# A change to a kernel

A Trainium2 kernel in raw Bass. Each change is traced through the code before it is run; then its result is given, and at the end why.

## The inputs

The reference program's inputs, by name, type and shape:

~~~text
x: float32 [50000, 128]
src: int32 [25000]
dst: int32 [25000]
edge_attr_128: float32 [25000, 128]
edge_type_1001: int32 [25000]
edge_weight: float32 [25000]
L0_gnn_W_self: float32 [2, 128, 128]
L0_gnn_b_self: float32 [2, 128]
L0_gnn_W_neigh: float32 [2, 128, 128]
L0_gnn_b_neigh: float32 [2, 128]
L0_gnn_layer_bias: float32 [2, 128]
L0_gnn_W_agg: float32 [128, 128]
L0_gnn_b_agg: float32 [128]
L1_gnn_W_lin: float32 [128, 128]
L1_gnn_b_lin: float32 [128]
L1_gnn_W_msg: float32 [128, 128]
L1_gnn_b_msg: float32 [128]
L1_gnn_W_upd: float32 [256, 128]
L1_gnn_b_upd: float32 [128]
L2_gnn_W1: float32 [256, 256]
L2_gnn_b1: float32 [256]
L2_gnn_ln_g: float32 [256]
L2_gnn_ln_b: float32 [256]
L2_gnn_W2: float32 [256, 128]
L2_gnn_b2: float32 [128]
L3_gnn_rel_emb: float32 [1001, 128]
L3_gnn_W1: float32 [128, 128]
L3_gnn_W2: float32 [128, 128]
L3_gnn_ln1_g: float32 [128]
L3_gnn_ln1_b: float32 [128]
L3_gnn_ln2_g: float32 [128]
L3_gnn_ln2_b: float32 [128]
~~~

## The kernel

This version passes the check below. Parts that the changes do not touch are left out, as marked.

~~~python
from contextlib import ExitStack
import concourse.bass as bass
from concourse import mybir
F32 = mybir.dt.float32
F16 = mybir.dt.float16
BF16 = mybir.dt.bfloat16
I32 = mybir.dt.int32
U16 = mybir.dt.uint16
ALU = mybir.AluOpType
ACT = mybir.ActivationFunctionType
AX_X = mybir.AxisListType.X
PE_ENGINE = mybir.EngineType.PE
ACT_ENGINE = mybir.EngineType.Activation
POOL_ENGINE = mybir.EngineType.Pool
P = 128
D = 128
N = 50000
E = 25000
NREL = 1001
HID = 256
K = 4
ROWS = K * P
GROUPS = -(-N // ROWS)
LAST_NODES = (N - (GROUPS - 1) * ROWS) // K
XROWS = GROUPS * ROWS
TILES = -(-E // P)
FULL_PARTS = E // TILES
REST = E - FULL_PARTS * TILES
BATCHES = TILES // K
STEPS = GROUPS + TILES - 1
FOURS = -(-STEPS // K)
CHUNKS = 7
PARTS_AT = (0, 13, 25, 37, BATCHES)
# ... lines 34 to 44 stand in the diff
RECORD = {"dst": FIELDS + D, "src": FIELDS}
SRC, DST, WEIGHT, TYPE, EDGE, DKEY, SKEY = range(7)
SLOPE = 0.2
EPS = 1e-5
BOTH = 4
SETTLE = None
IN_RANGE = "the table is built on the chip from counts of tiles and groups, which bound it"
def pipeline(engine, n, unroll, stages):
    ahead = min(item[1] for item in stages if item)
    stages = [item and (item[0], item[1] - ahead) for item in stages]
    lag_max = max(item[1] for item in stages if item)
    def step(j, u):
        for item in stages:
            if item is SETTLE:
                engine.drain()
                continue
            stage, lag = item
            slot = (u - lag) % unroll
# ... lines 63 to 69 left out
    def held(i, q, slot):
        if not isinstance(i, int) or i < n:
            stage(i, q, slot)
# ... lines 73 to 75 left out
def program(nc, t, out):
    ctx = ExitStack()
    with ctx:
        def sb(name, shape, dt=F32):
            return ctx.enter_context(nc.sbuf_tensor(name, shape, dt))
        def sem(name):
            return ctx.enter_context(nc.semaphore(name))
        def dram(name, shape, dt=F32):
# ... lines 84 to 86 left out
        rec_d = {n: dram(f"records_by_{n}", (P * TILES, width), I32) for n, width in RECORD.items()}
# ... lines 88 to 91 left out
        rel_edge_d = dram("rel_of_edges", (P, TILES, D))
# ... lines 93 to 117 left out
        NB = BLN + D
        bias3 = sb("bias3", [P, NB], BF16)
        bmsg_k = sb("bmsg_k", [3 * K + 3, ROWS], BF16)
        b_hid = sb("b_hid", [P, HID])
        b_out = sb("b_out", [P, D])
        g3 = sb("g3", [P, 2, D])
        b3 = sb("b3", [P, 2, D])
        stat = sb("stat", [P, 3, K, 6])
        mv = sb("mv", [P, 3, 4, K, 2])
        shift = sb("shift", [P, 3, 4, K])
        rstd = sb("rstd", [P, 3, 4, K])
        vare = sb("vare", [P, 3, 4, K])
        negmean = sb("negmean", [P, 3, 4, K])
        neg_half = sb("neg_half", [P, K])
        pos_half = sb("pos_half", [P, 11])
        record = sb("record", [P, TILES, FIELDS], I32)
        place = {"src": sb("place_src", [P, TILES], I32)}
        sorted_by = {"dst": sb("sorted_by_dst", [P, TILES, FIELDS], I32)}
# ... lines 136 to 141 stand in the diff
        group_at = {"src": sb("group_at_src", [P, STEPS + 3])}
        pick0 = {"src": sb("pick0_src", [P, STEPS])}
        pick1 = {"src": sb("pick1_src", [TILES - P, STEPS])}
        early = -(-nc.sbuf_base // 64) * 64
        sorted_by["src"] = sb("sorted_by_src", [P, TILES, FIELDS], I32)
        keys_s = sb("keys_s", [P, TILES])
        keys_t0 = sb("keys_t0", [P, P])
        keys_t1 = sb("keys_t1", [TILES - P, P])
        base = -(-nc.sbuf_base // 64) * 64
        class Arena:
            def __init__(self, at):
                self.at = at
            def __call__(self, name, shape, dt=F32):
                size = {F32: 4, I32: 4, F16: 2, BF16: 2, U16: 2}[dt]
                for n in shape[1:]:
                    size *= n
                held = nc.alloc_sbuf_tensor_at(name, shape, dt, offset=self.at)
                self.at += -(-size // 64) * 64
                return held
        front = Arena(base)
        total_row = {n: front(f"total_row_{n}", [1, GROUPS]) for n in ("dst", "src")}
        total_col = {n: front(f"total_col_{n}", [GROUPS, 1]) for n in ("dst", "src")}
        end_row_i = front("end_row_i", [1, GROUPS], I32)
        end_row_f = front("end_row_f", [1, GROUPS])
        end_col_i = front("end_col_i", [GROUPS, 1], I32)
# ... lines 167 to 170 left out
        tab_i = front("tab_i", [1, 4, STEPS + 3], I32)
        place["dst"] = front("place_dst", [P, TILES], I32)
        group_at["dst"] = front("group_at_dst", [P, STEPS + 3])
        pick0["dst"] = front("pick0_dst", [P, STEPS])
        pick1["dst"] = front("pick1_dst", [TILES - P, STEPS])
# ... lines 176 to 184 left out
        front.at = turned
        linked = front("linked_row", [GROUPS, ROWS], BF16)
        front.at = turned
# ... lines 188 to 197 left out
        src_i = front("src_i", [P, TILES], I32)
        dst_i = front("dst_i", [P, TILES], I32)
        type_i = front("type_i", [P, TILES], I32)
        weight = front("weight", [P, TILES])
        key_i = front("key_i", [P, TILES], I32)
        part_i = front("part_i", [P, TILES], I32)
        bin_f = front("bin_f", [P, TILES])
        low_f = {n: front(f"low_{n}", [P, TILES]) for n in ("dst", "src")}
        member = front("member", [P, MEMBERS, GROUPS], BF16)
        pause = front("pause", [P, 100])
        row = front("row", [P, ROW_RING, K, FIELDS + D], I32)
        counts_at = front.at
        in_eight = front("in_eight", [P, 8, GROUPS])
        counted_to, front.at = front.at, counts_at
        count = front("count", [GROUPS, ROWS])
        front.at = counted_to
        ahead = front("ahead", [P, 8, GROUPS])
        in_all = front("in_all", [P, GROUPS])
        total = front("total", [GROUPS, P])
        spot = front("spot", [P, TILES])
        spot_i = front("spot_i", [P, 28], I32)
        spot_p = front("spot_p", [P, 28], I32)
        spot_t = front("spot_t", [P, 28], I32)
        found = front("found", [P, 2, K, GROUPS])
# ... lines 222 to 234 stand in the diff
                self.hit_at, self.evac_at, self.end = at, held.at - (1 + pair) * evacs * ROWS * 4, held.at
# ... lines 236 to 246 stand in the diff
        sums = node("sums", [P, 8, ROWS])
        overlaid = node.at
        inv3 = node("inv3", [3, 8, ROWS], BF16)
        xres = node("xres", [P, 4, K, D])
        node.at = overlaid
        inv_all = node("inv_all", [P, 8, ROWS])
        sums2 = node("sums2", [P, 4, ROWS])
        loaded_to = node.at
        xT = node("xT", [P, 4, ROWS])
        nT = node("nT", [P, 4, ROWS])
        res = node("res", [P, 4, K, D])
        xout = node("xout", [P, 4, K, D])
        shared = node.at
        x2T = node("x2T", [P, 2, ROWS])
        above = node("above", [P, 2, ROWS])
        below = node("below", [P, 2, ROWS])
        aff = node("aff", [P, 8, K, D])
        node.at = shared
# ... lines 265 to 311 left out
        s_tab4 = sem("s_tab4")
        s_tab5 = sem("s_tab5")
        s_stage = sem("s_stage")
        rel_got = [sem(f"rel_got{b}") for b in range(4)]
        rel_put = [sem(f"rel_put{b}") for b in range(4)]
        pool_step = sem("pool_step")
        sp_step = sem("sp_step")
        class Count:
            def __init__(self, semaphore, base):
                self.sem, self.base = semaphore, base
            def __call__(self, n):
                return self.sem, self.base + n
        WINDOWS = {"l0a": ("dst", SRC, t["x"], "weight"), "l0b": ("dst", SRC, x1_d, "weight"),
                   "l1": ("src", DST, xa_d, "plain"),
                   "l3a": ("dst", SRC, xc_d, "rel"), "l3b": ("dst", SRC, x5_d, "rel")}
        BUFFERS = {name: paired if name == "l0a" else single for name in WINDOWS}
        def edge_totals(name):
            w = BUFFERS[name]
# ... lines 330 to 339 stand in the diff
        PHASES = ("d0", "d1", "d2", "d3a", "d3b")
        def node_totals(phase):
            front, late_a, late_b = {"d0": (3, 0, 0), "d1": (3, 1, 0), "d2": (4, 1, 0),
                                     "d3a": (2, 1, 0), "d3b": (2, 1, 1)}[phase]
            used = {"d0": "tx xT add iv nT mm below act",
                    "d1": "root0 tx xT add iv nT mm act x2 y res var rstd norm",
                    "d2": "root0 tx xT nT mm res var rstd xb txb xbT hm hc hst root1 hrs hn th hT ob o res2 o2 root2 rstd2 norm",
                    "d3a": "root0 iv nT mm aggr var rstd unit scaled norm act",
                    "d3b": "iv nT mm unit scaled shifted res2 norm"}[phase].split()
            made = {name: GROUPS for name in used}
            if phase == "d3b":
                made.update({name: GROUPS + BOTH for name in ("aggr", "moments", "roots", "shifts")})
            for slot in range(8):
                made[f"in{slot}"] = 16 * front * len(range(slot, GROUPS, 8))
            for slot in range(4):
                n = 16 * len(range(slot, GROUPS, 4))
                made[f"ra{slot}"] = late_a * n
                made[f"rb{slot}"] = late_b * n
                made[f"st{slot}"] = n
            return made
        handles, reached = {}, {}
        def counts(kind, totals):
            made = {}
            for name, total in totals.items():
# ... lines 364 to 368 left out
                made[name] = Count(handles[key], reached[key])
                reached[key] += total
            return made
# ... lines 372 to 379 left out
        def sums_stored(engine, phase, group=None):
            w, s = BUFFERS[FEEDS[phase]], edge_s[FEEDS[phase]]
            if group is not None:
                engine.wait_ge(*s[f"st{group % w.evacs}"](16 * (1 + w.pair) * (group // w.evacs + 1)))
                return
            for slot in range(w.evacs):
                engine.wait_ge(*s[f"st{slot}"](16 * (1 + w.pair) * len(range(slot, GROUPS, w.evacs))))
        def groups_out(engine, phase, groups):
            engine.wait_ge(*edge_s[FEEDS[phase]]["out"]((1 + BUFFERS[FEEDS[phase]].pair) * groups))
# ... lines 389 to 413 left out
        SORTS = ("dst", "src")
# ... lines 415 to 418 left out
        def attr_parts(b):
# ... lines 420 to 422 left out
            parts = [(held[lo:hi, :, :], whole[lo:hi, k:k + K, :]) for lo, hi in ((0, P - 16), (P - 16, FULL_PARTS))]
# ... lines 424 to 437 left out
        def _(sp):
            def held(semaphore, value):
                sp.wait_ge(semaphore, value)
                sp.sem_inc(sp_step, 1)
            sp.wait_ge(s_cdve, 1)
            for part, ap in edge_parts("dst", dst_i):
# ... lines 444 to 447 left out
            for b in range(BATCHES):
# ... lines 449 to 464 left out
            reload(sp, "dst")
            def rows_by_group(name):
                return inv_d[name].rearrange("(g a) n -> g a n", a=3)
            for at, name in enumerate(("l0", "l3")):
                sp.wait_ge(s_parts, at + 1)
                sp.dma_start(rows_by_group(name), parts[name][:, :, :]).then_inc(s_partst, 16)
            sp.wait_ge(s_parts, 3)
            sp.dma_start(inv_d["l1"], inverse[:, :]).then_inc(s_partst, 16)
            sp.wait_ge(s_parts, 4)
            for i in range(3):
                sp.dma_start(linked_d.rearrange("(g a k) p -> g a (k p)", a=3, k=K)[:, i, :], linked[:, :]).then_inc(s_partst, 16)
            sp.wait_ge(s_partst, 96)
            sp.wait_ge(s_relst, 16)
            sp.wait_ge(s_sorted, 16)
            stage_end(sp)
            def edges(name, n):
                stage_begin(sp, n)
                s = edge_s[name]
                if WINDOWS[name][3] == "rel":
# ... lines 484 to 498 stand in the diff
                s = node_s[phase]
                sp.wait_ge(*edge_s[FEEDS[phase]]["step"](BUFFERS[FEEDS[phase]].free_below(loaded_to)))
                def fetch_rows(buf, table):
                    def fetch(i, slot, semaphore):
                        p = LAST_NODES if table.shape[0] == N and isinstance(i, int) and i == GROUPS - 1 else P
                        sp.dma_start(buf[0:p, slot, :, :], table[bass.ds(i * ROWS, p * K), :].rearrange("(p k) d -> p k d", k=K))\
                          .then_inc(semaphore, 16)
                    return fetch
                def fetch_block(buf, table, count):
                    def fetch(i, slot, semaphore):
                        sp.dma_start(buf[0:count, slot, :], table[bass.ds(i * count, count), :]).then_inc(semaphore, 16)
                    return fetch
                def fetch_row_to_all(buf, table):
                    def fetch(i, slot, semaphore):
                        sp.dma_start(buf[:, slot, :], table[bass.ds(i, 1), :].rearrange("a n -> (a n)").partition_broadcast(P))\
                          .then_inc(semaphore, 16)
                    return fetch
                KINDS = {"all": fetch_row_to_all, "rows": fetch_rows, "sums": lambda buf, table: fetch_block(buf, table, P),
                         "inv": lambda buf, table: fetch_block(buf, table, 3), "link": lambda buf, table: fetch_block(buf, table, 3 * K)}
                def load(i, q, slot):
# ... lines 519 to 525 left out
                    for kind, buf, table in front:
                        KINDS[kind](buf, table)(i, slot, s[f"in{slot}"].sem)
                def late_load(kind, buf, table, name, free):
                    def stage(i, q, slot):
                        if later(i, 4):
                            held(*s[free](i - 3))
                        KINDS[kind](buf, table)(i, slot % 4, s[f"{name}{slot % 4}"].sem)
# ... lines 533 to 538 left out
                pipeline(sp, GROUPS, 8, [(load, 0)] + [(late_load(*item[:-1]), item[-1]) for item in late] + [(store, lag)])
# ... lines 540 to 557 left out
        def _(pool):
            def held(semaphore, value):
                pool.wait_ge(semaphore, value)
                pool.sem_inc(pool_step, 1)
# ... lines 562 to 568 left out
            pool.affine_select(out=ident[:, :], in_=ident[:, :], compare_op=ALU.not_equal, fill=1.0, base=0,
                               pattern=[[-1, P]], channel_multiplier=1)
            pool.affine_select(out=below_p[:, :], in_=below_p[:, :], compare_op=ALU.is_ge, fill=1.0, base=0,
                               pattern=[[-1, P]], channel_multiplier=1)
            pool.affine_select(out=upto_p[:, :], in_=upto_p[:, :], compare_op=ALU.is_gt, fill=1.0, base=0,
                               pattern=[[-1, P]], channel_multiplier=1)
            pool.iota(node_of[:, :], pattern=[[1, K], [K, P]], base=0, channel_multiplier=0, allow_small_or_imprecise_dtypes=True)
            pool.iota(iota_t[:, :], pattern=[[1, STEPS + 3]], base=0, channel_multiplier=0, allow_small_or_imprecise_dtypes=True)
            pool.iota(iota_p[:, :], pattern=[[P, 2]], base=0, channel_multiplier=1, allow_small_or_imprecise_dtypes=True)
            pool.iota(iota_e[:, :], pattern=[[1, TILES]], base=0, channel_multiplier=TILES, allow_small_or_imprecise_dtypes=True)
            pool.drain().then_inc(s_const, 1)
            def scatter(name, rows):
                n = SORTS.index(name)
                for b in range(BATCHES):
                    if b >= 4:
                        held(s_scat[b % 4], base_of(n, b % 4) + 64 * (b // 4))
                    of = rows(b)
                    for k in range(b * K, b * K + K):
                        pool.indirect_dma_start(out=rec_d[name], out_offset=bass.IndirectOffsetOnAxis(ap=place[name][:, k:k + 1], axis=0),
                                                in_=of(k), in_offset=None)\
# ... lines 589 to 596 left out
                    pool.memset(pause[:, :], 0.0)
                    pool.drain()
                held(s_row[b % ROW_RING], rows_in(b))
                return lambda k: row[:, b % ROW_RING, k % K, :]
            def as_turned(b):
                if b == 0:
                    held(s_place, 14)
                held(*node_s["d0"]["tx"](2 * b + 1))
                return lambda k: record[:, k, :]
            def base_of(n, b):
                return n * 64 * len(range(b, BATCHES, 4))
            pool.wait_ge(s_rel_in, 16)
            pool.tensor_tensor(rel_sq[:, :, :], rel_in[:, :, :], rel_in[:, :, :], ALU.mult).then_inc(s_relsq, 1)
            pool.wait_ge(s_relss, 1)
            pool.tensor_tensor(rel_nm[:, :], rel_ss[:, :], pos_half[0:91, :], ALU.pow).then_inc(s_relnm, 1)
            scatter("dst", as_placed)
            stage_end(pool)
            def edges(name, n):
# ... lines 615 to 623 stand in the diff
                                skip_runtime_bounds_check_because=IN_RANGE)
                        held(s["step"].sem, free[j % 4] & 511)
# ... lines 626 to 634 stand in the diff
                held(*s[f"in{slot}"](48 * (q + 1)))
                pool.tensor_tensor(sums[:, slot, :], sums[:, slot, :], xT[:, slot % 4, :], ALU.add).then_inc(s["add"].sem, 1)
            def join(i, q, slot):
                s = node_s["d1"]
                held(*s["act"](i + 1))
                if later(i, 2):
                    held(*s["y"](i - 1))
                pool.tensor_tensor(x2T[:, slot % 2, :], above[:, slot % 2, :], below[:, slot % 2, :], ALU.subtract)\
                    .then_inc(s["x2"].sem, 1)
            def scale(phase, layer):
                s = node_s[phase]
                def stage(i, q, slot):
                    held(*s["unit"](i + 1))
                    pool.tensor_tensor(aff[:, slot, :, :], aff[:, slot, :, :],
                                       g3[:, layer:layer + 1, :].to_broadcast([P, K, D]), ALU.mult).then_inc(s["scaled"].sem, 1)
                return stage
            def power(phase, n, ready, done, shifted=True):
                s = node_s[phase]
# ... lines 653 to 671 left out
            def rel_rows(half):
# ... lines 673 to 675 left out
                for k in range(2 * (half % 2), 2 * (half % 2) + 2):
                    pool.indirect_dma_start(out=rel_get[:, b % 4, k, :], out_offset=None, in_=rel_d,
                                            in_offset=bass.IndirectOffsetOnAxis(ap=sorted_by["dst"][:, b * K + k, TYPE:TYPE + 1], axis=0))\
                        .then_inc(rel_got[b % 4], 16)
            def rel_store(b):
                held(rel_got[b % 4], 64 * (b // 4 + 1))
                pool.dma_start(rel_edge_d[:, b * K:(b + 1) * K, :], rel_get[:, b % 4, :, :]).then_inc(rel_put[b % 4], 16)
            def d2():
# ... lines 684 to 695 left out
                for b in range(4):
                    held(rel_put[b], 16 * len(range(b, BATCHES, 4)))
# ... lines 698 to 709 left out
            beside("d3a", ("scaled", "rstd"), lambda: pipeline(pool, GROUPS, 8, [(scale("d3a", 0), 8), (power("d3a", 0, "var", "rstd"), 6)]))
            edges("l3b", 5)
            pipeline(pool, GROUPS + BOTH, 8, [(up_to(GROUPS, scale("d3b", 1)), 8), (power_both, 6)])
# ... lines 713 to 716 left out
        def _(dve):
# ... lines 718 to 733 left out
            def members(name, nodes):
                dve.tensor_scalar(part_i[:, :], nodes[:, :], 9, None, ALU.arith_shift_right)
                dve.tensor_scalar(key_i[:, :], nodes[:, :], ROWS - 1, None, ALU.bitwise_and)
# ... lines 737 to 741 left out
                for c in range(4):
                    lo, n = K * PARTS_AT[c], K * (PARTS_AT[c + 1] - PARTS_AT[c])
                    at = member_at(name, lo)
                    if name == "src" and at < TILES:
                        dve.wait_ge(s_degree, at + n)
                    dve.tensor_tensor(member[:, at:at + n, :],
                                      iota_t[:, 0:GROUPS].rearrange("p (a b) -> p a b", a=1).to_broadcast([P, n, GROUPS]),
                                      bin_f[:, lo:lo + n].rearrange("p (k a) -> p k a", a=1).to_broadcast([P, n, GROUPS]), ALU.is_equal)\
# ... lines 750 to 766 left out
            def places(name):
# ... lines 768 to 781 left out
                for i in range(BATCHES):
                    j = i % CHUNKS
                    if i >= 2:
                        dve.wait_ge(s_moved, BATCHES * n + i - ((1, 3)[j] if j < 2 else 2) + 1)
# ... lines 786 to 791 left out
                    if j == CHUNKS - 1:
# ... lines 793 to 797 left out
                        dve.tensor_scalar(spot_p[:, :], spot_i[:, :], P - 1, None, ALU.bitwise_and)
# ... lines 799 to 806 left out
            def counts_of(name):
# ... lines 808 to 812 left out
                of = count[:, :].rearrange("g (k p) -> g k p", k=K)
                dve.tensor_tensor(of[:, 1:K, :], upto[:, 1:K, :], upto[:, 0:K - 1, :], ALU.subtract)
                dve.tensor_tensor(of[:, 0, 1:P], upto[:, 0, 1:P], upto[:, K - 1, 0:P - 1], ALU.subtract)
                dve.tensor_tensor(of[:, 0, 0:1], upto[:, 0, 0:1], upto[:, K - 1, P - 1:P], ALU.add)
# ... lines 817 to 833 left out
            def step_tables(name):
# ... lines 835 to 847 left out
                dve.tensor_scalar(past_ring[:, 0:BATCHES], iota_t[0:GROUPS, K - 1:K - 1 + TILES:K], end_col[:, 0:1], None, ALU.is_ge)
                dve.drain()
                dve.tensor_scalar(past[:, :], iota_t[0:GROUPS, :], end_col[:, 1:2], None, ALU.is_gt)
                dve.drain().then_inc(s_tab1, 1)
                dve.wait_ge(s_tab2, n + 1)
                dve.tensor_copy(group_at[name][:, :], ps[:, 7, 0:STEPS + 3])
                dve.tensor_tensor(ring_tab[name][:, 0:BATCHES], ps[0:1, 7, STEPS + 3:STEPS + 3 + BATCHES], iota_t[0:1, K:K + TILES:K], ALU.add)
                dve.drain()
                dve.tensor_tensor(tile_at[:, :], iota_t[:, :], group_at[name][:, :], ALU.subtract)
                dve.drain()
                dve.tensor_scalar(pick0[name][:, :], tile_at[:, 0:STEPS], iota_p[:, 0:1], None, ALU.is_equal)
                dve.tensor_scalar(pick1[name][:, :], tile_at[0:TILES - P, 0:STEPS], iota_p[0:TILES - P, 1:2], None, ALU.is_equal)
                dve.tensor_copy(tab_i[:, 0, :], tile_at[0:1, :])
                dve.tensor_copy(tab_i[:, 1, :], group_at[name][0:1, :])
                dve.drain()
                dve.tensor_scalar(tab_i[:, 2, :], tab_i[:, 0, :], RING - 1, None, ALU.bitwise_and)
                dve.tensor_scalar(tab_i[:, 3, :], tab_i[:, 0, :], 2, None, ALU.arith_shift_right)
                dve.tensor_scalar(wait_tab[name][:, :, 1], tab_i[:, 1, K - 1:STEPS + 3:K], 1, GROUPS, ALU.add, ALU.min)
                dve.drain()
                dve.tensor_scalar(wait_tab[name][:, :, 0], tab_i[:, 3, K - 1:STEPS + 3:K], 1, BATCHES, ALU.add, ALU.min)
                dve.tensor_copy(step_tab[name][:, :, 0:K], tab_i[:, 2, :].rearrange("a (q j) -> a q j", j=K))
# ... lines 869 to 874 stand in the diff
                dve.wait_ge(s_sorted, 16 * (n + 1))
                dve.tensor_copy(keys_s[:, :], sorted_by[name][:, :, (DKEY, SKEY)[n]].bitcast(F32)).then_inc(s_tab3, 1)
                dve.wait_ge(s_tab4, n + 1)
                dve.tensor_copy(keys_t0[:, :], ps[:, 6, 0:P])
                dve.tensor_copy(keys_t1[:, :], ps[0:TILES - P, 6, P:2 * P])
                dve.drain().then_inc(s_tab3, 1)
            def nodes_of_steps(name):
                n = SORTS.index(name)
                dve.wait_ge(s_tab5, n + 1)
                dve.scalar_tensor_tensor(out=node_at[name][:, :], in0=group_at[name][:, 0:STEPS], scalar=-float(ROWS), in1=ps[:, 7, 0:STEPS],
                                         op0=ALU.mult, op1=ALU.add)
                dve.drain()
            dve.wait_ge(s_dst, 32)
            members("dst", dst_i)
            records()
            dve.wait_ge(s_relsq, 1)
            dve.reduce_sum(rel_ss[:, :], rel_sq[:, :, :], axis=AX_X).then_inc(s_relss, 1)
            places("dst")
            dve.memset(zeros[:, :], 0.0)
            dve.memset(ones_bf[:, :], 1.0)
            dve.memset(past_ring[:, :], 0.0)
            for name in SORTS:
                dve.memset(ring_tab[name][:, :], 0)
# ... lines 898 to 903 stand in the diff
            dve.tensor_copy(w_c1[:, :], ps[:, 0, 0:D])
            dve.tensor_copy(w_c2[:, :], ps[:, 0, D:2 * D])
            dve.tensor_tensor(brow[:, 0, BUPD:BUPD + D], ps[0:1, 0, 2 * D:3 * D], brow_upd[:, :], ALU.add)
            dve.tensor_copy(brow[:, 0, BMSG:BMSG + D], ps[0:1, 0, 3 * D:4 * D])
            dve.drain()
            dve.tensor_tensor(brow[:, 0, :], brow[:, 0, :], brow[:, 1, :], ALU.add)
            dve.tensor_tensor(b_l0b[:, :], col3[:, 0:1], col3[:, 1:2], ALU.add)
            dve.drain()
            dve.tensor_tensor(brow[:, 0, :], brow[:, 0, :], brow[:, 2, :], ALU.add)
            dve.tensor_tensor(b_l0b[:, :], b_l0b[:, :], col3[:, 2:3], ALU.add)
            dve.drain()
            dve.tensor_scalar(b_below[:, :], b_l0b[:, :], -SLOPE, None, ALU.mult)
            for i in range(3):
                dve.tensor_copy(bparts[:, i, :], brow[:, i % 2, :])
                dve.drain()
                if i < 2:
                    dve.tensor_tensor(brow[:, (i + 1) % 2, :], brow[:, i % 2, :], bparts[:, i, :], ALU.subtract)
                    dve.drain()
# ... lines 922 to 926 left out
            dve.drain()
            dve.tensor_tensor(rel_in[:, :, :], rel_in[:, :, :],
                              rel_ss[:, :].rearrange("p (r a) -> p r a", a=1).to_broadcast([91, 11, D]), ALU.mult)\
               .then_inc(s_relok, 1)
            members("src", src_i)
            places("src")
            counts_of("dst")
            in_parts("l0", 1.0, 1.0)
            in_parts("l3", 0.0, 1.0)
            step_tables("src")
            counts_of("src")
            in_parts("l1", 0.0, 1.0)
            dve.tensor_scalar(linked[:, :], count[:, :], 1.0, None, ALU.min).then_inc(s_parts, 1)
            keys_of_tiles("dst")
            nodes_of_steps("dst")
            stage_end(dve)
            def edges(name, n):
                stage_begin(dve, n)
# ... lines 945 to 951 stand in the diff
                        if i >= HITS:
                            dve.wait_ge(*s["step"](i - HITS + 1))
                        dve.tensor_scalar(hit[:, i % HITS, :], node_of[:, :], node_at[by][:, i:i + 1], None, ALU.is_equal)\
                           .then_inc(s["hit"].sem, 1)
                    made[0] = max(made[0], min(upto, STEPS))
                def four(buf, b):
                    return buf[:, (b * K) % RING:(b * K) % RING + K, :]
                def upper(buf, b):
# ... lines 960 to 974 stand in the diff
                            at = (b * K + k) % RING
                            last = dve.scalar_tensor_tensor(out=got[:, at, :], in0=rel[:, b % 4, k, :], scalar=dot4[:, b % 2, k:k + 1],
                                                            in1=got[:, at, :], op0=ALU.mult, op1=ALU.add)
# ... lines 978 to 991 stand in the diff
            def row_stats(*items, behind=1):
                def rows(n, buf, given):
                    def stage(i, q, slot):
                        for there in given:
                            dve.wait_ge(*there(i + 1))
                        for k in range(K):
                            dve.bn_stats(stat[:, n, k, :], buf[:, slot % buf.shape[1], k, :])
                    return stage
                def halves(n):
                    def stage(i, q, slot):
                        for k in range(K):
                            dve.bn_aggr(mv[:, n, slot % 4, k, :], stat[:, n, k, :])
                    return stage
                def moments(n, done):
                    def stage(i, q, slot):
                        at = slot % 4
                        dve.tensor_scalar(negmean[:, n, at, :], mv[:, n, at, :, 0:1].rearrange("p k a -> p (k a)"), -1.0, None, ALU.mult)
                        dve.tensor_scalar(vare[:, n, at, :], mv[:, n, at, :, 1:2].rearrange("p k a -> p (k a)"), EPS, None, ALU.add)\
# ... lines 1010 to 1139 left out
        def _(act):
# ... lines 1141 to 1154 left out
            def edges(name, n):
                stage_begin(act, n)
                s = edge_s[name]
                by = WINDOWS[name][0]
                w = BUFFERS[name]
                halves = ((0, sum_d[name]), (1, sum_d["l2"]))[0:1 + w.pair]
# ... lines 1161 to 1166 left out
                for g in range(GROUPS):
                    slot = g % w.evacs
                    if g % 4 == 0:
                        _, done = nc.values_load_multi_w_load_instructions(
                            group_tab[by][0:1, g:g + 4], engines=[ACT_ENGINE], min_val=1, max_val=STEPS,
                            skip_runtime_bounds_check_because=IN_RANGE)
                    if g >= w.evacs:
                        act.wait_ge(*s[f"st{slot}"](16 * len(halves) * (g // w.evacs)))
# ... lines 1175 to 1182 left out
            def norm(phase, dest, done, free, rows=None, n=0, ready="rstd", behind=0):
                rows = res if rows is None else rows
                s = node_s[phase]
                ring = dest.shape[1]
                def stage(i, q, slot):
                    at = slot % 4
                    act.wait_ge(*s[ready](i + 1 + behind))
                    if later(i, ring):
                        if free:
                            act.wait_ge(*s[free](i - ring + 1))
                        else:
                            act.wait_ge(*s[f"st{at}"](16 * (2 * q + slot // 4)))
                    for k in range(K):
                        last = act.activation(dest[:, slot % ring, k, :], rows[:, slot % rows.shape[1], k, :], ACT.Identity,
                                              bias=shift[:, n, at, k:k + 1], scale=rstd[:, n, at, k:k + 1])
                    last.then_inc(s[done].sem, 1)
                return stage
            def moments(phase, norms, done):
                s = node_s[phase]
                def stage(i, q, slot):
                    at = slot % 4
                    act.wait_ge(*s["aggr"](i + 1))
                    act.activation(negmean[:, norms, at, :], mv[:, norms, at, :, 0], ACT.Copy, scale=-1.0)
# ... lines 1206 to 1214 left out
            def d0():
                s = node_s["d0"]
                def negative(i, q, slot):
# ... lines 1218 to 1220 left out
                    act.activation(below[:, slot % 2, :], ps[:, 4 + slot % 4, :], ACT.Relu, scale=-SLOPE).then_inc(s["below"].sem, 1)
                pipeline(act, GROUPS, 8, [(negative, 7), (copy_xT(s), 3)])
            def d1():
                s = node_s["d1"]
                def leaky(i, q, slot):
# ... lines 1226 to 1229 left out
                    act.activation(below[:, slot % 2, :], ps[:, 4 + slot % 2, :], ACT.Relu, bias=b_below[:, :], scale=-SLOPE)\
                       .then_inc(s["act"].sem, 1)
                pipeline(act, GROUPS, 8, [(leaky, 7), (copy_xT(s), 3), (norm("d1", xout, "norm", None), 13)])
            def d2():
# ... lines 1234 to 1239 left out
                def silu(i, q, slot):
# ... lines 1241 to 1243 left out
                    for h in range(2):
                        last = act.activation(hidT[:, slot % 2, h, :], ps[:, 6 + h, :], ACT.Silu, bias=ln_b[:, h:h + 1], scale=ln_g[:, h:h + 1])
# ... lines 1246 to 1281 left out
        def _(pe):
# ... lines 1283 to 1287 left out
            def moved(name):
                n = SORTS.index(name)
                for i in range(BATCHES):
                    pe.wait_ge(s_member, 4 * n + part_of(i) + 1)
                    h = i % CHUNKS % 2
                    last = pe.matmul(ps[:, 2 + h, 0:K * GROUPS], ident_bf[:, :], four_members(name, i), start=(i < 2),
                                     stop=(i >= BATCHES - 2), skip_group_check=True)
                    if i == BATCHES - 1:
# ... lines 1296 to 1312 left out
                for i in range(BATCHES):
                    pe.wait_ge(s_spot, BATCHES * n + i + 1)
# ... lines 1315 to 1344 left out
                pe.matmul(ps[:, 7, 0:STEPS], keys_t0[:, :], pick0[name][:, :], start=True, stop=False)
                pe.matmul(ps[:, 7, 0:STEPS], keys_t1[:, :], pick1[name][:, :], start=False, stop=True).then_inc(s_tab5, 1)
            pe.wait_ge(s_cdve, 3)
            moved("dst")
            step_tables("dst")
            pe.wait_ge(s_win, 16 * len(small_loads))
            pe.matmul(ps[:, 0, 0:D], w_linT[:, :], w_upd[:, 0, :], start=True, stop=True, skip_group_check=True)
            pe.matmul(ps[:, 0, D:2 * D], w_msgT[:, :], w_upd[:, 1, :], start=True, stop=True, skip_group_check=True)
            pe.matmul(ps[0:1, 0, 2 * D:3 * D], b_lin[:, :], w_upd[:, 0, :], start=True, stop=True, skip_group_check=True)
            pe.matmul(ps[0:1, 0, 3 * D:4 * D], b_msg[:, :], w_upd[:, 1, :], start=True, stop=True, skip_group_check=True).then_inc(s_comb, 1)
            moved("src")
            step_tables("src")
            counted(2 * TILES)
            keys_of_tiles("dst")
            nodes_of_steps("dst")
            pe.wait_ge(s_brow, 16 * (3 + 6 * K))
            stage_end(pe)
            def edges(name, n):
# ... lines 1363 to 1379 stand in the diff
                        for part in (w.got_hi[h][:, bass.ds(slot, 1), 1:2 * D:2], w.rest_hi[h][:, bass.ds(slot, 1), 1:2 * D:2],
                                     w.tail[h][:, bass.ds(slot, 1), 0:D]):
                            last = pe.matmul(into, part.rearrange("p a d -> p (a d)"), w.hit[:, i % w.hits, :], start=False, stop=False,
# ... lines 1383 to 1389 stand in the diff
                    pe.wait_ge(s["msg"].sem, ready & 63)
                    pe.wait_ge(s["zero"].sem, clear & 127)
# ... lines 1392 to 1398 stand in the diff
                    keys_of_tiles("src")
            def first(i):
                return isinstance(i, int) and i == 0
            def transposes(s, phase, front):
                def stage(i, q, slot):
                    if first(i):
                        groups_out(pe, phase, GROUPS - 2)
                    pe.wait_ge(*s[f"in{slot}"](16 * front * (q + 1)))
                    if later(i, 2):
                        pe.wait_ge(*s["xT"](i - 1))
                    for k in range(K):
                        last = pe.transpose(ps[:, 2 + slot % 2, k * P:(k + 1) * P], xin[:, slot, k, :], ident[:, :])
                    last.then_inc(s["tx"].sem, 1)
                return stage
            def spread(s, bank, front, phase=None):
                def stage(i, q, slot):
                    if phase and first(i):
                        groups_out(pe, phase, GROUPS)
# ... lines 1417 to 1421 left out
            def bias(bank, lo, n, width):
                pe.matmul(ps[:, bank, 0:ROWS], ones_bf[:, :],
                          bias3[:, lo:lo + width].rearrange("p (a d) -> p a d", a=1).to_broadcast([P, n, width]),
# ... lines 1425 to 1584 left out
~~~

## The check

Each version is built for the chip and then run in the instruction-level simulator with its race detector on. The run must end, and the outputs must be finite and agree with the reference within bounds. A version can fail by a data race, a semaphore race, a deadlock, NaN or inf, wrong values, a read of memory that it has not written, or a refusal by the build. The simulator fills memory that was never written with NaN and refuses most reads of bytes that still belong to an earlier tile.

## Change 1, to the kernel above

~~~diff
--- before.py
+++ after.py
@@ -34,11 +34,12 @@
 MEMBERS = TILES + K * PARTS_AT[2]
 NO_NODE = 60000.0
 BANKS = 4
-RING = 16
-HITS = 100
+RING = 32
+HITS = 84
+RING_PAIR = 16
 HITS_PAIR = 96
 EVAC_PAIR = 3
-NEED = 104 - RING
+NEED = 104
 EVAC = 4
 ROW_RING = 8
 FIELDS = 8
@@ -136,6 +137,7 @@
         node_at = {n: sb(f"node_at_{n}", [P, STEPS]) for n in ("dst", "src")}
         link3 = sb("link3", [3 * K + 3, 8, P], BF16)
         step_tab = {n: sb(f"step_tab_{n}", [1, FOURS, 2 * K], I32) for n in ("dst", "src")}
+        pair_tab = sb("pair_tab", [1, FOURS, 2 * K], I32)
         wait_tab = {n: sb(f"wait_tab_{n}", [1, FOURS, 2], I32) for n in ("dst", "src")}
         group_tab = {n: sb(f"group_tab_{n}", [1, 104], I32) for n in ("dst", "src")}
         ring_tab = {n: sb(f"ring_tab_{n}", [1, 56], I32) for n in ("dst", "src")}
@@ -222,13 +224,13 @@
         low_hit = front("low_hit", [P, 4, ROWS], BF16)
         parts = {n: front(f"parts_{n}", [GROUPS, 3, ROWS], BF16) for n in ("l0", "l3")}
         class Window:
-            def __init__(self, name, at, hits, evacs, pair):
+            def __init__(self, name, at, ring, hits, evacs, pair):
                 held = Arena(at)
-                self.hits, self.evacs, self.pair = hits, evacs, pair
+                self.ring, self.hits, self.evacs, self.pair = ring, hits, evacs, pair
                 self.hit = held(f"hit{name}", [P, hits, ROWS], BF16)
-                self.got = [held(f"got{name}{n}", [P, RING, D]) for n in range(1 + pair)]
-                self.rest = [held(f"rest{name}{n}", [P, RING, D]) for n in range(1 + pair)]
-                self.tail = [held(f"tail{name}{n}", [P, RING, 2 * D], BF16) for n in range(1 + pair)]
+                self.got = [held(f"got{name}{n}", [P, ring, D]) for n in range(1 + pair)]
+                self.rest = [held(f"rest{name}{n}", [P, ring, D]) for n in range(1 + pair)]
+                self.tail = [held(f"tail{name}{n}", [P, ring, 2 * D], BF16) for n in range(1 + pair)]
                 self.evac = [held(f"evac{name}{n}", [P, evacs, ROWS]) for n in range(1 + pair)]
                 self.got_hi = [buf[:, :, :].bitcast(BF16) for buf in self.got]
                 self.rest_hi = [buf[:, :, :].bitcast(BF16) for buf in self.rest]
@@ -236,11 +238,10 @@
             def free_below(self, end):
                 first, last = (base - self.hit_at) // (2 * ROWS), -(-(end - self.hit_at) // (2 * ROWS))
                 return 1 + max(i for i in range(STEPS) if first <= i % self.hits < last)
-        single = Window("", base, HITS, EVAC, False)
-        paired = Window("_pair", early, HITS_PAIR, EVAC_PAIR, True)
+        single = Window("", base, RING, HITS, EVAC, False)
+        paired = Window("_pair", early, RING_PAIR, HITS_PAIR, EVAC_PAIR, True)
         late = Arena(single.end)
         rel = late("rel", [P, 4, K, D])
-        prod = late("prod", [P, K, D])
         dot4 = late("dot4", [P, 2, K])
         node = Arena(base)
         xin = node("xin", [P, 8, K, D])
@@ -330,10 +331,10 @@
             rel_loads = 16 * (WINDOWS[name][3] == "rel")
             made = {"hit": STEPS, "msg": BATCHES, "zero": GROUPS, "step": STEPS, "out": GROUPS * (1 + w.pair), "free": BATCHES * w.pair,
                     "refl": BATCHES * (rel_loads > 0)}
+            for b in range(w.ring // K):
+                made[f"got{b}"] = 64 * len(range(b, BATCHES, w.ring // K))
             for b in range(4):
-                made[f"got{b}"] = 64 * len(range(b, BATCHES, 4))
-                made[f"rel{b}"] = rel_loads * len(range(b, BATCHES, 4))
-                made[f"pair{b}"] = 16 * w.pair * len(range(b, BATCHES, 4))
+                made[f"side{b}"] = (rel_loads + 16 * w.pair) * len(range(b, BATCHES, 4))
             for b in range(w.evacs):
                 made[f"st{b}"] = 16 * (1 + w.pair) * len(range(b, GROUPS, w.evacs))
             return made
@@ -484,15 +485,15 @@
                     for b in range(BATCHES):
                         if b >= 4:
                             sp.wait_ge(*s["refl"](b - 3))
-                        sp.dma_start(rel[:, b % 4, :, :], rel_edge_d[:, b * K:(b + 1) * K, :]).then_inc(s[f"rel{b % 4}"].sem, 16)
+                        sp.dma_start(rel[:, b % 4, :, :], rel_edge_d[:, b * K:(b + 1) * K, :]).then_inc(s[f"side{b % 4}"].sem, 16)
                 if BUFFERS[name].pair:
                     attr = rec_d["dst"].rearrange("(p k) f -> p k f", p=P)
                     for b in range(BATCHES):
                         if b >= 4:
                             sp.wait_ge(*s["free"](b - 3))
-                        at = b * K % RING
+                        at = b * K % RING_PAIR
                         sp.dma_start(paired.got[1][:, at:at + K, :].bitcast(I32), attr[:, b * K:b * K + K, FIELDS:FIELDS + D])\
-                          .then_inc(s[f"pair{b % 4}"].sem, 16)
+                          .then_inc(s[f"side{b % 4}"].sem, 16)
                 if name == "l0b":
                     reload(sp, "src")
             def nodes(phase, front, front_free, late, ready, dest, lag):
@@ -615,9 +616,10 @@
                 stage_begin(pool, n)
                 s = edge_s[name]
                 by, field, table, kind = WINDOWS[name]
+                ring = BUFFERS[name].ring
                 for b in range(BATCHES):
-                    if b >= 4:
-                        j = b - 4
+                    if b >= ring // K:
+                        j = b - ring // K
                         if j % 4 == 0:
                             _, free = nc.values_load_multi_w_load_instructions(
                                 ring_tab[by][0:1, j:j + 4], engines=[POOL_ENGINE], min_val=1, max_val=STEPS + 1,
@@ -626,9 +628,9 @@
                         if BUFFERS[name].pair:
                             pool.sem_inc(s["free"].sem, 1)
                     for k in range(b * K, b * K + K):
-                        pool.indirect_dma_start(out=BUFFERS[name].got[0][:, k % RING, :], out_offset=None, in_=table,
+                        pool.indirect_dma_start(out=BUFFERS[name].got[0][:, k % ring, :], out_offset=None, in_=table,
                                                 in_offset=bass.IndirectOffsetOnAxis(ap=sorted_by[by][:, k, field:field + 1], axis=0))\
-                            .then_inc(s[f"got{b % 4}"].sem, 16)
+                            .then_inc(s[f"got{b % (ring // K)}"].sem, 16)
             def add_x(i, q, slot):
                 s = node_s["d1"]
                 held(*s["xT"](i + 1))
@@ -869,6 +871,9 @@
                 dve.tensor_scalar(tab_i[:, 0, :], tab_i[:, 1, :], BANKS - 1, None, ALU.bitwise_and)
                 dve.drain()
                 dve.tensor_copy(step_tab[name][:, :, K:2 * K], tab_i[:, 0, :].rearrange("a (q j) -> a q j", j=K))
+                if name == "dst":
+                    dve.tensor_scalar(pair_tab[:, :, 0:K], step_tab[name][:, :, 0:K], RING_PAIR - 1, None, ALU.bitwise_and)
+                    dve.tensor_copy(pair_tab[:, :, K:2 * K], tab_i[:, 0, :].rearrange("a (q j) -> a q j", j=K))
                 dve.drain()
             def keys_of_tiles(name):
                 n = SORTS.index(name)
@@ -898,6 +903,7 @@
                 dve.memset(group_tab[name][:, :], 0)
                 dve.memset(step_tab[name][:, :, :], 0)
                 dve.memset(wait_tab[name][:, :, :], 0)
+            dve.memset(pair_tab[:, :, :], 0)
             step_tables("dst")
             dve.wait_ge(s_win, 16 * len(small_loads))
             dve.wait_ge(s_comb, 1)
@@ -945,7 +951,7 @@
                 s = edge_s[name]
                 by, field, table, kind = WINDOWS[name]
                 w = BUFFERS[name]
-                hit, got, HITS = w.hit, w.got[0], w.hits
+                hit, got, HITS, RING = w.hit, w.got[0], w.hits, w.ring
                 made = [0]
                 def hits(upto):
                     for i in range(made[0], min(upto, STEPS)):
@@ -960,15 +966,16 @@
                     return buf[:, (b * K) % RING:(b * K) % RING + K, 1:2 * D:2]
                 hits(32)
                 for b in range(BATCHES):
-                    dve.wait_ge(*s[f"got{b % 4}"](64 * (b // 4 + 1)))
+                    lots = w.ring // K
+                    dve.wait_ge(*s[f"got{b % lots}"](64 * (b // lots + 1)))
                     if kind == "weight":
                         dve.tensor_tensor(four(got, b), four(got, b),
                                           sorted_by[by][:, b * K:b * K + K, WEIGHT:WEIGHT + 1].bitcast(F32).to_broadcast([P, K, D]), ALU.mult)
                         dve.drain()
                     if kind == "rel":
-                        dve.wait_ge(*s[f"rel{b % 4}"](16 * (b // 4 + 1)))
+                        dve.wait_ge(*s[f"side{b % 4}"](16 * (b // 4 + 1)))
                         for k in range(K):
-                            dve.tensor_tensor_reduce(out=prod[:, k, :], in0=got[:, (b * K + k) % RING, :], in1=rel[:, b % 4, k, :], scale=-2.0,
+                            dve.tensor_tensor_reduce(out=w.rest[0][:, (b * K + k) % RING, :], in0=got[:, (b * K + k) % RING, :], in1=rel[:, b % 4, k, :], scale=-2.0,
                                                      scalar=0.0, op0=ALU.mult, op1=ALU.add, accum_out=dot4[:, b % 2, k:k + 1])
                         dve.drain()
                         for k in range(K):
@@ -978,14 +985,14 @@
                         last.then_inc(s["refl"].sem, 1)
                         dve.drain()
                     if w.pair:
-                        dve.wait_ge(*s[f"pair{b % 4}"](16 * (b // 4 + 1)))
+                        dve.wait_ge(*s[f"side{b % 4}"](16 * (b // 4 + 1)))
                     for n in range(1 + w.pair):
                         dve.tensor_tensor(four(w.rest[n], b), four(w.got[n], b), upper(w.got_hi[n], b), ALU.subtract)
                     dve.drain()
                     for n in range(1 + w.pair):
                         last = dve.tensor_tensor(four(w.tail[n], b)[:, :, 0:D], four(w.rest[n], b), upper(w.rest_hi[n], b), ALU.subtract)
                     last.then_inc(s["msg"].sem, 1)
-                    hits(min(32 + 18 * (b + 1), b * K + K + NEED))
+                    hits(min(32 + 18 * (b + 1), max(b * K + K + NEED - RING, b * K + HITS - 4)))
                 hits(STEPS)
                 if name == "l0b":
                     keys_of_tiles("src")
@@ -1363,17 +1370,18 @@
                 stage_begin(pe, n)
                 s = edge_s[name]
                 by = WINDOWS[name][0]
-                def numbers(table, q, lo, hi):
+                w = BUFFERS[name]
+                steps = pair_tab if w.pair else step_tab[by]
+                def numbers(q, lo, hi):
                     return nc.values_load_multi_w_load_instructions(
-                        table[by][0:1, q, lo:hi], engines=[PE_ENGINE], min_val=0, max_val=TILES,
+                        steps[0:1, q, lo:hi], engines=[PE_ENGINE], min_val=0, max_val=TILES,
                         skip_runtime_bounds_check_because=IN_RANGE)[1]
                 def waits_of(q):
                     return nc.values_load_multi_w_load_instructions(
                         wait_tab[by][0:1, q:q + 2, :].rearrange("a q f -> a (q f)"), engines=[PE_ENGINE], min_val=0, max_val=TILES,
                         skip_runtime_bounds_check_because=IN_RANGE)[1]
-                w = BUFFERS[name]
                 def products(i, slot, bank):
-                    slot = nc.s_assert_within(slot, 0, RING - 1, skip_runtime_bounds_check_because=IN_RANGE)
+                    slot = nc.s_assert_within(slot, 0, w.ring - 1, skip_runtime_bounds_check_because=IN_RANGE)
                     bank = nc.s_assert_within(bank, 0, BANKS - 1, skip_runtime_bounds_check_because=IN_RANGE)
                     for h in range(1 + w.pair):
                         into = ps[:, BANKS * h:BANKS * h + BANKS, :][:, bass.ds(bank, 1), :].rearrange("p a n -> p (a n)")
@@ -1383,7 +1391,7 @@
                                              skip_group_check=True)
                     last.then_inc(s["step"].sem, 1)
                 waits = waits_of(0)
-                of = numbers(step_tab, 0, 0, 2 * K)
+                of = numbers(0, 0, 2 * K)
                 for q in range(FOURS):
                     ready, clear = waits[2 * (q % 2):2 * (q % 2) + 2]
                     pe.wait_ge(*s["hit"](min(K * q + K, STEPS)))
@@ -1392,7 +1400,7 @@
                     for j in range(min(K, STEPS - K * q)):
                         products(K * q + j, of[j], of[K + j])
                     if q + 1 < FOURS:
-                        of = numbers(step_tab, q + 1, 0, 2 * K)
+                        of = numbers(q + 1, 0, 2 * K)
                         if q % 2:
                             waits = waits_of(q + 1)
                 if name == "l0b":
~~~

### Trace

1. Hunks in order.
- Constants: `RING` 16→32, `HITS` 100→84, new `RING_PAIR = 16`, `NEED` 88→104.
- New `pair_tab` [1, FOURS, 8] I32, allocated before `early`.
- `Window` takes `ring`, which sizes `got`, `rest`, `tail`. `single` has 32, `paired` 16. `prod` is removed.
- `edge_totals`: `got{b}` for b < ring//K; `rel{b}` and `pair{b}` merge into `side{b}`.
- SP: rel and attr loads increment `side{b % 4}`; attr slot uses `RING_PAIR`.
- Pool: gather lookback `ring // K`, slot `k % ring`, semaphore `got{b % (ring // K)}`.
- DVE `step_tables("dst")`: two new writes of `pair_tab`, one reading `step_tab`; memset of `pair_tab`.
- DVE `edges`: local `RING`, waits on `got`/`side`, reduce output into `w.rest[0]`, new `hits` bound.
- PE: `numbers` reads `pair_tab` for the paired window; bound `w.ring - 1`.

2. Sizes. GROUPS = 98, TILES = 196, BATCHES = 49, STEPS = 293, FOURS = 74, STEPS + 3 = 296 = 74·4.

3. Space per partition. `single` before: hit 100·1024 = 102400, got/rest/tail 3·8192 = 24576, evac 4·2048 = 8192, total 135168. After: 84·1024 = 86016, 3·16384 = 49152, 8192, total 143360, so +8192. `prod` frees 2048. `pair_tab` adds 74·8·4 = 2368 to both `early` and `base`. The end of `late` moves up by 8192 − 2048 + 2368 = 8512 bytes, the other arenas by 2368. `paired` keeps its size, 98304 + 49152 + 12288 = 159744. The value of `base` depends on allocations left out, so the total cannot be formed.

4. Semaphores. `single` windows: `got0`..`got7`; b = 0 waits `got0` ≥ 64, b = 8 waits `got0` ≥ 128, b = 48 waits `got0` ≥ 64·7 = 448, and `64 * len(range(0, 49, 8))` = 448. Do two batches on one semaphore fly together? Batch b is held on `step` with `free[j % 4]`, j = b − 8, and those steps need `msg` of batch b − 8, which follows DVE's wait on that batch's gathers. One batch per semaphore is in flight. `side`: no window has both rel loads and pair loads, since only l0a is paired and its kind is "weight"; where a window has either, totals are 16 per batch, matching `16 * (b // 4 + 1)`. Handles: four more `got`, four fewer after the merge. The counts agree.

5. Pool lookback. `ring_tab` entry j is the step count at which tiles up to 4j + 3 are finished; it does not depend on the ring. With ring 32, batch b overwrites slots of batch b − 8, which is j. Loads occur at j = 0, 4, …, 40; `ring_tab[0:1, 40:44]` lies within 56. For `paired`, ring // K = 4 gives the old j = b − 4. Closed by `held(s["step"].sem, free[j % 4] & 511)`.

6. Reduce into `rest[0]`. Does the earlier write to slot (4b + k) % 32 meet PE reading `rest_hi` of tile 4(b − 8) + k? DVE first waits `got{b % 8}`, whose gathers were issued after Pool's hold on `step` for batch b − 8. The later `tensor_tensor(four(w.rest[n], b), …)` write comes after two `dve.drain()` calls. Shape [P, D] F32 in SBUF equals that of `prod[:, k, :]`. The slot is free at that time.

7. `hits` bound and deadlock. `single`: max(4b + 4 + 104 − 32, 4b + 80) = 4b + 80. Hit i waits `step` ≥ i − 83; the highest i is 4b + 79, needing 4b − 4 steps. Steps below 4b − 4 have tile ≤ step, since tile = step − group, and fours end at 4b − 5, so batches ≤ b − 2 suffice; their `msg` is sent. Does PE have enough hits to free Pool? Batch b + 1 needs tiles up to 4(b − 7) + 3 = 4b − 25 done. The group adds at most 97, so about step 4b + 73, rounded to the four ending below 4b + 76. The bound 4b + 80 covers it. The cap 32 + 18(b + 1) is 50, 68, 86, 104 for b = 0..3 and stops binding at b = 3 (92 < 104); holds start at b = 8. `paired`: max(4b + 4 + 88, 4b + 84 − 4 with local HITS = 96, that is 4b + 92) = 4b + 92, the former value 4b + 4 + 88. No cycle appears.

8. `pair_tab` values. Column 0:K of `step_tab` holds tile & 31 through `tab_i[:, 2, :]`; & 15 gives tile & 15, which matches `k % 16` for `paired`. Columns K:2K copy the bank, as in `step_tab`. The memset writes the table before `step_tables("dst")`, and drains lie between. PE reads it after `stage_end`/`stage_begin`, whose bodies are left out. All operands are I32 in SBUF on one partition, legal for VectorE.

9. Neighbours of the new `tensor_scalar`. The sequence on DVE is:
- `dve.tensor_copy(step_tab[name][:, :, 0:K], tab_i[:, 2, :]…)`
- `dve.tensor_scalar(tab_i[:, 0, :], tab_i[:, 1, :], BANKS - 1, …)`
- `dve.drain()`
- `dve.tensor_copy(step_tab[name][:, :, K:2 * K], …)`
- new `dve.tensor_scalar(pair_tab[:, :, 0:K], step_tab[name][:, :, 0:K], …)`
- new copy into `pair_tab[:, :, K:2 * K]`, then `dve.drain()`.

Is `step_tab[:, :, 0:K]` read unordered after its write? Line 868 writes it; the hunk begins at old line 869 with the `tab_i[:, 0, :]` instruction, and line 870 is the drain. The read follows that drain. The instruction directly in front writes columns K:2K, elements 4..7 of each row of 8; the read takes elements 0..3. The two patterns interleave but share no byte. The Trainium skill, "VectorE: DVE Perf Modes", warns that a same-engine read right after a write can be stale without a semaphore; that concerns bytes just written, and here these bytes were written before the drain. `tab_i[:, 0, :]` is also read after that drain. The two `pair_tab` writes are disjoint in the same way.

10. Overlay of window and node buffers. `free_below(loaded_to)` uses `self.hits`. `loaded_to − base`: xin 16384, sums 16384, then `inv_all` 16384 and `sums2` 8192, at least 57344 bytes, 56 hit slots; allocations between are only partly printed. That stays within 84 slots, so loads touch only `hit`. For `single`, steps 252..292 map to slots 0..40, so the wait becomes 293, all steps; before, 200..255 gave 256. The wait is stricter and reachable. `evac_at` is computed from `held.at` and follows the new layout. Node buffers above 86016 bytes now overlay `got`, `rest`, `tail` instead of `hit`; these are last read by PE steps, which precede the `out` counts that `groups_out` waits on. The calls that guard the `evac` overlay are left out. `paired` relative to `base` is unchanged, as both shift by 2368.

11. Weighing. No printed line gives a fault. Rings, semaphore totals and hit bounds agree for both windows. The riskiest new access is the read of `step_tab[name][:, :, 0:K]` into `pair_tab`, closed by the `dve.drain()` after the `BANKS - 1` instruction; next is the early write to `w.rest[0]`, closed by the `got` wait. Open points are the SBUF growth and the moved `evac` overlay, neither decidable from the printed lines. The version is expected to pass.

Verdict before the run: it passes the check (chance of passing: 77 in 100).

### Result

The version passed the check. It also gave the right result on a Trainium2 chip.

## Why change 1 passed

A near version failed with a data race:

~~~text
RaceCondition: Single-core race (core 0)
WRITE(prod_124) without proper synchronization with prior op WRITE(prod_124) which is DVE instruction #7123, but this WRITE is only synchronized with DVE instructions through #7090.
Prior Instruction I-29766 : DVE TENSOR_TENSOR_REDUCE wait:S[e_side0]>=224 out=[dt.float32@prod_124_set:[[256, 128], [1, 128]], dt.float32@dot4_125_set:[[8, 128], [1, 1]]] in=[dt.float32@got0_110_set:[[4096, 128], [1, 128]], dt.float32@rel_123_set:[[2048, 128], [1, 128]], 0, -2] isa_opcode=174 verify=True op_name=TENSOR_TENSOR_REDUCE rd1_en=True subdim=0 shape=CustomDveShape.TTSS imm2=0.0 row=1 perf_max=0 stateful=False 
[cut]
~~~

From that version to this one:

~~~diff
--- before.py
+++ after.py
@@ -243,5 +243,4 @@
         late = Arena(single.end)
         rel = late("rel", [P, 4, K, D])
-        prod = late("prod", [P, 2, D])
         dot4 = late("dot4", [P, 2, K])
         node = Arena(base)
@@ -977,5 +976,5 @@
                         dve.wait_ge(*s[f"side{b % 4}"](16 * (b // 4 + 1)))
                         for k in range(K):
-                            dve.tensor_tensor_reduce(out=prod[:, k % 2, :], in0=got[:, (b * K + k) % RING, :], in1=rel[:, b % 4, k, :], scale=-2.0,
+                            dve.tensor_tensor_reduce(out=w.rest[0][:, (b * K + k) % RING, :], in0=got[:, (b * K + k) % RING, :], in1=rel[:, b % 4, k, :], scale=-2.0,
                                                      scalar=0.0, op0=ALU.mult, op1=ALU.add, accum_out=dot4[:, b % 2, k:k + 1])
                         dve.drain()
~~~

The weakest place was the discarded output of `tensor_tensor_reduce`. Four reduces run for k = 0..3 with no `dve.drain()` between them. The message gives the race detector's rule: a DVE write onto bytes of an earlier DVE write needs synchronization, and queue order does not count. The Trainium skill, "VectorE: DVE Perf Modes", reports a same-engine read after write as unsafe; it reports no measurement for write after write.

The near version shrank `prod` to `[P, 2, D]` and wrote `prod[:, k % 2, :]`. The row of 256 = 2·128 in `prod_124` matches that shape. I-29766 carries `S[e_side0]>=224`, so it is a k = 0 reduce, likely batch 0 of l3a (13·16 from l0a, plus 16). The second write is k = 2, the only other write to slot 0 before the `dve.drain()` that follows the loop. No printed line reads `prod`, so wrong results on a chip are unlikely (not run).

The original was protected by `prod[:, k, :]` with K slots. This version writes `w.rest[0][:, (b * K + k) % RING, :]`, four different slots per batch. Two `dve.drain()` calls precede the subtract that rewrites them. PE's reads for batch b − 8 are closed by the `got` wait behind `held(s["step"].sem, free[j % 4] & 511)`.

The trace in hindsight. The forecast was right. Step 6 came nearest: it closed `rest[0]` against PE and the later subtract, but never asked whether the four undrained reduces overlap each other, which the near version broke.

Step 7: "4b + 84 − 4" is false; the term is 4b + 96 − 4. Its result, 4b + 92, holds.

Step 10: "only partly printed" is false; `xin` to `sums2` are all printed and total exactly 57344 bytes. "Instead of `hit`" holds only from 86016 to 102400 bytes above `base`; `aff`, from 102400 to 118784, already lay over `got` and `rest` of `single` before the change.

Steps 8 and 10 rested on left-out lines (`stage_end`, `stage_begin`, the calls that guard the `evac` overlay). The pass settles the SBUF growth and, for the runs made, the `evac` overlay.

To carry over. When a scratch output of DVE instructions in a loop is shrunk or moved in raw Bass, list the slots written between two drains and check that none repeats, even if the output is never read. If it moves into a ring buffer, also find the wait that frees that slot from its last reader.
